# A change to a kernel

A Trainium2 kernel in raw Bass. Each change is traced through the code before it is run; then its result is given, and at the end why.

## The inputs

From the reference program:

~~~python
kernel_name = 'mk_adaln_d1_jaxref_r8_85358e'
_drawn_inputs = setup_inputs
def setup_inputs(seed: int=0):
    np.random.seed(seed)
    _w = jnp.asarray
    def _L0_attn_setup():
        import jax, jax.numpy as jnp
        import numpy as np
        B, T, D = (4, 256, 128)
        key = jax.random.key(seed)
        kx, kq, kk, kv = jax.random.split(key, 4)
        scale = 1.0 / np.sqrt(D)
        return {'x': jax.random.normal(kx, (B, T, D), dtype=jnp.float32), 'Wq': jax.random.normal(kq, (D, D), dtype=jnp.float32) * scale, 'Wk': jax.random.normal(kk, (D, D), dtype=jnp.float32) * scale, 'Wv': jax.random.normal(kv, (D, D), dtype=jnp.float32) * scale}
    _L0_attn_in = _L0_attn_setup()
    def _L0_ffn_setup():
        import jax, jax.numpy as jnp
        import numpy as np
        D = 128
        H = 256
        E = 8
        TOP_K = 2
        N_SHARED = 1
        B, S = (2, 128)
        key = jax.random.key(seed)
        ks = jax.random.split(key, 12)
        sc = 0.02
        return {'hidden': jax.random.normal(ks[0], (B, S, D), jnp.float32), 'router_w': jax.random.normal(ks[1], (D, E), jnp.float32) * sc, 'router_b': jnp.zeros((E,), jnp.float32), 'sw1': jax.random.normal(ks[2], (D, H), jnp.float32) * sc, 'sb1': jnp.zeros((H,), jnp.float32), 'sw2': jax.random.normal(ks[3], (H, D), jnp.float32) * sc, 'sb2': jnp.zeros((D,), jnp.float32), 'rw1': jax.random.normal(ks[4], (E, D, H), jnp.float32) * sc, 'rb1': jnp.zeros((E, H), jnp.float32), 'rw2': jax.random.normal(ks[5], (E, H, D), jnp.float32) * sc, 'rb2': jnp.zeros((E, D), jnp.float32)}
    _L0_ffn_in = _L0_ffn_setup()
    _L0_c = _w((lambda *s: np.random.randn(*s).astype(np.float32) * 0.05)(4, 128))
    _L0_wmod = _w((lambda *s: np.random.randn(*s).astype(np.float32) * 0.05)(128, 6 * 128) * 128 ** (-0.5))
    _d = {'L0_attn_x': _L0_attn_in['x'], 'L0_attn_Wq': _L0_attn_in['Wq'], 'L0_attn_Wk': _L0_attn_in['Wk'], 'L0_attn_Wv': _L0_attn_in['Wv'], 'L0_ffn_router_w': _L0_ffn_in['router_w'], 'L0_ffn_router_b': _L0_ffn_in['router_b'], 'L0_ffn_sw1': _L0_ffn_in['sw1'], 'L0_ffn_sb1': _L0_ffn_in['sb1'], 'L0_ffn_sw2': _L0_ffn_in['sw2'], 'L0_ffn_sb2': _L0_ffn_in['sb2'], 'L0_ffn_rw1': _L0_ffn_in['rw1'], 'L0_ffn_rb1': _L0_ffn_in['rb1'], 'L0_ffn_rw2': _L0_ffn_in['rw2'], 'L0_ffn_rb2': _L0_ffn_in['rb2'], 'L0_c': _L0_c, 'L0_wmod': _L0_wmod}
    _x0 = _d['L0_attn_x']
    _d['L0_attn_x'] = jax.random.normal(jax.random.fold_in(jax.random.key(seed), 1), (4, 512, 128), dtype=_x0.dtype)
    del _x0
    return _d
def setup_inputs(seed=0):
    import zlib
    import numpy as np
    out = dict(_drawn_inputs(seed))
    spreads = {'L0_ffn_router_b': (0.0, 0.8),
     'L0_ffn_sb1': (0.0, 0.8),
     'L0_ffn_sb2': (0.0, 0.287),
     'L0_ffn_rb1': (0.0, 0.8),
     'L0_ffn_rb2': (0.0, 0.8)}
    factors = {'L0_ffn_router_w': 8.0,
     'L0_ffn_sw1': 6.067,
     'L0_ffn_sw2': 5.556,
     'L0_ffn_rw1': 8.0,
     'L0_ffn_rw2': 8.0}
    for name, (base, spread) in spreads.items():
        noise = np.random.default_rng([zlib.crc32(name.encode()), seed]).standard_normal(out[name].shape)
        drawn = base * np.exp(spread * noise) if base else spread * noise
        out[name] = jnp.asarray(drawn.astype(out[name].dtype))
    for name, factor in factors.items():
        out[name] = (out[name] * factor).astype(out[name].dtype)
    return out
~~~

## The kernel

This version passes the check below. Parts that the changes do not touch are left out, as marked.

~~~python
import concourse.bass as bass
from concourse import mybir
from contextlib import ExitStack
import math
F32 = mybir.dt.float32
F32R = mybir.dt.float32r
ALU = mybir.AluOpType
ACT = mybir.ActivationFunctionType
AX = mybir.AxisListType
P = 128
EPS = 1e-5
def adaln_attention_moe(nc, x, early, late, router_b, w1, w2, rb2, out):
    B, S, D = x.shape
    T = S // P
    E = rb2.shape[0]
    NE = E + 1
    HC = w1.shape[2] // P
    NK = NE * HC
    assert D == P and S == 512 and w1.shape[1] == NE
    SCALE = float(D) ** -0.5
    HB = 2
    HT = T // HB
    U = B * HB
    KW = 64 + E
    WHOLE = 96
    H2_LATE = ((B - 2, 3), (B - 1, 9))
    LOGITS_LATE = ((B - 3, 0), (B - 2, 5), (B - 1, 12))
    AHEAD = 4
    ASIDES = (1, 1, 0, 1, 1, 2, 1, 2, 1, 1, 1, 2, 0, 4)
    ROUTE_STEPS = 18
    ROUTE_AT = (6, 0)
    WT_AT = (13, 12)
    with ExitStack() as ctx:
        def sb(name, shape, dt=F32):
            return ctx.enter_context(nc.sbuf_tensor(name, shape, dt))
        def sem(name):
            return ctx.enter_context(nc.semaphore(name))
        def full(t):
            return t.bitcast(F32)
# ... lines 40 to 47 left out
        router_w = late_sb[:, o:o + E]; o += E
        b1 = late_sb[:, o:o + NK].rearrange("p (e c) -> p e c", c=HC); o += NK
        sb2 = late_sb[:, o:o + 1]
        rb_sb = sb("rb_sb", [P, E])
# ... lines 52 to 57 left out
        euler = sb("euler", [P, T, E])
        w_sb = sb("w_sb", [P, 2 * NE * HC * P])
        w1_sb = w_sb[:, 0:NE * HC * P].rearrange("p (e n) -> p e n", e=NE)
        w2_sb = w_sb[:, NE * HC * P:].rearrange("p (e n) -> p e n", e=NE)
        w1_hi = sb("w1_hi", [P, NE, HC * P], F32R)
        w1_lo = sb("w1_lo", [P, NE, HC * P], F32R)
        w2_hi = sb("w2_hi", [P, NE, HC * D], F32R)
        w2_lo = sb("w2_lo", [P, NE, HC * D], F32R)
        silu_e = sb("silu_e", [P, B])
        silu_d = sb("silu_d", [P, B])
        silu_r = sb("silu_r", [P, B])
        silu_s = sb("silu_s", [P, B])
        SA, CA, SB, CB, GA, GB = range(6)
        IN_WMOD = (0, 1, 3, 4, 2, 5)
# ... lines 72 to 99 left out
        n_hi = sb("n_hi", [P, 2, T, D], F32R)
        n_lo = sb("n_lo", [P, 2, T, D], F32R)
        ht_hi = sb("ht_hi", [P, 2, S], F32R)
        ht_lo = sb("ht_lo", [P, 2, S], F32R)
        q_hi = sb("q_hi", [P, 2, S], F32R)
        q_lo = sb("q_lo", [P, 2, S], F32R)
        nmax = sb("nmax", [P, B, T])
        rsum = sb("rsum", [P, B, T])
        rinv = sb("rinv", [P, B, T])
        n_mid = sb("n_mid", [P, T, D])
        p_sb = sb("p_sb", [P, T, S])
        pt_hi = sb("pt_hi", [P, HB, T, HT * P], F32R)
        pt_lo = sb("pt_lo", [P, HB, T, HT * P], F32R)
        ct_hi = sb("ct_hi", [P, HT * P], F32R)
        ct_lo = sb("ct_lo", [P, HT * P], F32R)
        n2_sb = sb("n2_sb", [P, T, D])
        lg = sb("lg", [P, B, T, E])
        lmax = sb("lmax", [P, B, T])
        le = sb("le", [P, B, T, E])
        ex = sb("ex", [P, B, T, E])
        es = sb("es", [P, T])
        er = sb("er", [P, T])
        pr = sb("pr", [P, T, E])
        pr_left = sb("pr_left", [P, T, E])
        top = sb("top", [P, T])
        is_top = sb("is_top", [P, T, E])
        first_of = sb("first_of", [P, T])
        chosen = sb("chosen", [P, 2, T, E])
        wt = sb("wt", [P, T, E])
        wst = sb("wst", [P, T, WHOLE + E])
        wt_t = sb("wt_t", [KW, 2, S], F32R)
        wt_rows = sb("wt_rows", [WHOLE + E, 2, S])
        wb_even = sb("wb_even", [P, E, S])
        wb = (wb_even, w_sb[:, 0:E * S].rearrange("p (e s) -> p e s", e=E))
        wt_dram = nc.dram_tensor("wt_dram", [B, E, S], F32).ap()
        h2 = sb("h2", [P, 2, S])
        h2_hi = sb("h2_hi", [P, B, S], F32R)
        h2_lo = sb("h2_lo", [P, B, S], F32R)
        SL = 4
        act_sb = p_sb
        t_sb = nh_sb[:].rearrange("p a t d -> p a (t d)")
        t_hi = pt_hi[:].rearrange("p a k q -> p (a k q)").rearrange("p (a s) -> p a s", a=SL)
        t_lo = pt_lo[:].rearrange("p a k q -> p (a k q)").rearrange("p (a s) -> p a s", a=SL)
        out_sb = x_sb[:, 0:2]
        y_sb = x_sb[:, 2:4].rearrange("p b t d -> p b (t d)")
        bank = [ctx.enter_context(nc.psum_tensor(f"bank{i}", [P, 512], F32)) for i in range(8)]
        s_ps, t_ps = bank[0:2], bank[2:4]
        a_ps, q_ps, c_ps, o_ps = bank[4:8]
        hid_ps = bank[0:AHEAD]
        acc_ps = bank[6:8]
        y_last_ps = (a_ps, q_ps)
        early_in = sem("early_in")
        x_in = [sem(f"x_in{b}") for b in range(B)]
        late_in = sem("late_in")
        small_in = sem("small_in")
        w1_in = sem("w1_in")
        w2_in = sem("w2_in")
        stored = [sem(f"stored{i}") for i in range(2)]
        stored_last = sem("stored_last")
        consts_ready = sem("consts_ready")
        silu_exp_ready = sem("silu_exp_ready")
        silu_steps = sem("silu_steps")
        modulation_mm = sem("modulation_mm")
        cols_ready = sem("cols_ready")
        cols1_ready = sem("cols1_ready")
        g_cols_steps = sem("g_cols_steps")
        wv_ga_ready = sem("wv_ga_ready")
# ... lines 167 to 196 left out
        row_max_ready = sem("row_max_ready")
        probs_ready = sem("probs_ready")
        p_transposed = sem("p_transposed")
        pt_hi_ready = sem("pt_hi_ready")
        pt_lo_ready = sem("pt_lo_ready")
        context_ready = sem("context_ready")
        ct_hi_ready = sem("ct_hi_ready")
        ct_lo_ready = sem("ct_lo_ready")
        attention_ready = sem("attention_ready")
        rinv_ready = sem("rinv_ready")
        x1_ready = sem("x1_ready")
        stats2_ready = sem("stats2_ready")
        mean_var2_ready = sem("mean_var2_ready")
        var_eps2_ready = sem("var_eps2_ready")
        rstd2_ready = sem("rstd2_ready")
        n2_ready = sem("n2_ready")
        n2_transposed = sem("n2_transposed")
        h2_ready = sem("h2_ready")
        h2_hi_ready = sem("h2_hi_ready")
        h2_lo_ready = sem("h2_lo_ready")
        router_mm = sem("router_mm")
        logits_ready = sem("logits_ready")
        route_steps_done = sem("route_steps_done")
        router_exp_ready = sem("router_exp_ready")
        logit_max_ready = sem("logit_max_ready")
        logits_less_max_ready = sem("logits_less_max_ready")
        wst_ready = sem("wst_ready")
        wst_transposed = sem("wst_transposed")
        wt_rows_ready = sem("wt_rows_ready")
        wt_t_ready = sem("wt_t_ready")
        hidden_ready = sem("hidden_ready")
        gelu_ready = sem("gelu_ready")
        wt_stored = sem("wt_stored")
        wb_in = {e: sem(f"wb_in{e}") for e in range(1, NE)}
        weighed_ready = sem("weighed_ready")
        t_hi_ready = sem("t_hi_ready")
        t_lo_ready = sem("t_lo_ready")
        accumulated = sem("accumulated")
        y_ready = sem("y_ready")
        y_transposed = sem("y_transposed")
        out_ready = sem("out_ready")
        block = ctx.enter_context(nc.Block())
        def q_pieces(b):
            return ((q_ps[:, 0:P], slice(0, P)), (c_ps[:, P:S], slice(P, S))) if b == 0 else ((q_ps[:], slice(0, S)),)
        def q_count(b, n):
            return b + 1 + (n if b == 0 else 1)
        def weighed(K):
            b, k = divmod(K, NK)
            return b * (NK - HC) + max(0, k + 1 - HC)
        @block.sync
        def _(sp):
            def load_x(b):
                sp.dma_start(x_sb[:, b], x[b].rearrange("(p t) d -> p t d", t=T)).then_inc(x_in[b], 16)
            load_x(0)
            sp.dma_start(early_sb[:], early).then_inc(early_in, 16)
            sp.dma_start(late_sb[:], late).then_inc(late_in, 16)
            for b in range(1, B):
                load_x(b)
            sp.dma_start(w1_sb, w1).then_inc(w1_in, 16)
            sp.dma_start(w2_sb, w2).then_inc(w2_in, 16)
            sp.wait_ge(consts_ready, 6)
            for q in (0, 32, 64):
                sp.dma_start(rb2_sb[q:q + E, :], rb2).then_inc(small_in, 16)
            sp.dma_start(rb_sb[:], router_b.to_broadcast([P, E])).then_inc(small_in, 16)
            def spread_weights(b):
                sp.wait_ge(wt_rows_ready, b + 1)
                sp.dma_start(wt_dram[b], wt_rows[WHOLE:WHOLE + E, b % 2]).then_inc(wt_stored, 16)
                sp.wait_ge(wt_stored, 16 * (b + 1))
                if b == 1:
                    sp.wait_ge(w_lo_ready, NE)
                for e in range(1, NE):
                    if b:
                        sp.wait_ge(wb_in[e], 16 * b)
                    if b >= 2:
                        sp.wait_ge(weighed_ready, (b - 1) * (NK - HC) - (NE - 1 - e) * HC)
                    sp.dma_start(wb[b % 2][:, e - 1], wt_dram[b, e - 1:e].to_broadcast([P, S])).then_inc(wb_in[e], 16)
            def store(b):
                sp.wait_ge(out_ready, b + 1)
                sp.dma_start(out[b].rearrange("(p t) d -> p t d", t=T), out_sb[:, b % 2]).then_inc(stored[b % 2], 16)
            def store_half(h):
                ts = slice(h * HT, (h + 1) * HT)
                sp.wait_ge(out_ready, B + h)
                sp.dma_start(out[B - 1].rearrange("(p t) d -> p t d", t=T)[:, ts], out_sb[:, (B - 1) % 2, ts]).then_inc(stored_last, 16)
            for b in range(B):
                spread_weights(b)
                if b:
                    store(b - 1)
            for h in range(HB):
                store_half(h)
            for i in range(2):
                sp.wait_ge(stored[i], 16 * ((B - i) // 2))
            sp.wait_ge(stored_last, 16 * HB)
        @block.gpsimd
        def _(pool):
            pool.memset(half[:], -0.5).then_inc(consts_ready, 1)
            pool.memset(ident[:], 0.0).then_inc(consts_ready, 1)
            for e in range(E):
                i = pool.memset(order[:, e:e + 1], float(E - e))
            i.then_inc(consts_ready, 1)
            pool.memset(wst[:], 0.0).then_inc(consts_ready, 1)
            pool.memset(rb2_sb[:], 0.0).then_inc(consts_ready, 1)
            pool.memset(euler[:], math.e).then_inc(consts_ready, 1)
            pool.wait_ge(consts_ready, 6)
            pool.affine_select(out=ident[:], in_=ident[:], compare_op=ALU.not_equal, fill=1.0, base=0,
                               pattern=[[-1, P]], channel_multiplier=1).then_inc(consts_ready, 1)
            def rsqrt_var(n, b, ves, rss):
                pool.wait_ge(ves, b + 1)
                pool.tensor_tensor(rstd[:, n, b], ve[:, n, b], half[:], ALU.pow).then_inc(rss, 1)
                pool.wait_ge(rss, b + 1)
            def norm1(b):
                rsqrt_var(0, b, var_eps1_ready, rstd1_ready)
                if b < 2:
                    return
                normalise(0, b, x_sb, (n_transposed, n_hi_ready, n_lo_ready), b - 1, n_sb[:, b % 2], n_ready)
            def normalise(n, b, src, readers, read, dst, done):
                pool.tensor_tensor(n_mid[:], src[:, b], mv[:, n, b, :, 0:1].to_broadcast([P, T, D]), ALU.subtract).then_inc(centred, 1)
                pool.wait_ge(centred, b - 1 if n == 0 else b + B - 1)
                for reader in readers:
                    pool.wait_ge(reader, read)
                pool.tensor_tensor(dst, n_mid[:], rstd[:, n, b, :, None].to_broadcast([P, T, D]), ALU.mult).then_inc(done, 1)
            def norm2(b):
                rsqrt_var(1, b, var_eps2_ready, rstd2_ready)
                normalise(1, b, x1_sb, (n2_transposed,), b, n2_sb[:], n2_ready)
            def n_split_lo(b):
                pool.wait_ge(n_hi_ready, b + 1)
                pool.wait_ge(n_ready, b + 1)
                if b >= 2:
                    pool.wait_ge(context_ready, HB * (b - 1))
                pool.tensor_tensor(n_lo[:, b % 2], n_sb[:, b % 2], full(n_hi[:, b % 2]), ALU.subtract).then_inc(n_lo_ready, 1)
            def add_vrow(b):
                pool.wait_ge(vrow_ready, 1)
                pool.wait_ge(n_ready, b + 1)
                pool.tensor_tensor(x_sb[:, b], x_sb[:, b], vrow[:, b:b + 1].to_broadcast([P, T, D]), ALU.add).then_inc(vrow_added, 1)
            def router_exp(b):
                pool.wait_ge(logits_less_max_ready, b + 1)
                pool.tensor_tensor(ex[:, b], euler[:], le[:, b], ALU.pow).then_inc(router_exp_ready, 1)
            def h2_split_lo(b):
                pool.wait_ge(h2_hi_ready, b + 1)
                pool.tensor_tensor(h2_lo[:, b], h2[:, b % 2], full(h2_hi[:, b]), ALU.subtract).then_inc(h2_lo_ready, 1)
            def weights_lo(e):
                pool.wait_ge(w_hi_ready, e + 1)
                pool.tensor_tensor(w1_lo[:, e], w1_sb[:, e], full(w1_hi[:, e]), ALU.subtract)
                pool.tensor_tensor(w2_lo[:, e], w2_sb[:, e], full(w2_hi[:, e]), ALU.subtract).then_inc(w_lo_ready, 1)
            norm1(0)
            norm1(1)
            n_split_lo(0)
            pool.wait_ge(late_in, 16)
            pool.wait_ge(g_cols_steps, 4)
            pool.tensor_tensor(wv_ga[:], wv[:, None].to_broadcast([P, B, D]), ga[:, :, None].to_broadcast([P, B, D]),
                               ALU.mult).then_inc(wv_ga_ready, 1)
            for u in range(U):
                b, first = u // HB, u % HB == 0
                if first and b:
                    add_vrow(b - 1)
                    if u == 2:
                        pool.wait_ge(wvg_hi_ready, 1)
                        pool.tensor_tensor(wvg_lo[:], wvg[:], full(wvg_hi[:]), ALU.subtract).then_inc(wvg_lo_ready, 1)
                    n_split_lo(b)
                if u == U - 1:
                    h2_split_lo(0)
                if not first and b + 2 < B:
                    norm1(b + 2)
                if u == 1:
                    pool.wait_ge(wvt_ga_ready, 1)
                    pool.wait_ge(cols1_ready, 1)
                    pool.tensor_tensor(wvg[:], wvt_ga[:], ca1[:, :, None].to_broadcast([P, B, D]), ALU.mult).then_inc(wvg_ready, 1)
                if not first and b >= 2:
                    norm2(b - 2)
                if u >= 3:
                    for e in range(NE * (u - 3) // (U - 3), NE * (u - 2) // (U - 3)):
                        weights_lo(e)
            add_vrow(B - 1)
            norm2(B - 2)
            router_exp(1)
            norm2(B - 1)
            h2_split_lo(1)
            for b in range(2, B):
                h2_split_lo(b)
                router_exp(b)
        @block.scalar
        def _(act):
            act.wait_ge(early_in, 16)
            act.activation(silu_e[:], c_t, ACT.Exp, scale=-1.0).then_inc(silu_exp_ready, 1)
            def n_split_hi(b):
                act.wait_ge(n_ready, b + 1)
                if b >= 2:
                    act.wait_ge(context_ready, HB * (b - 1))
                    act.wait_ge(n_lo_ready, b - 1)
                act.activation(n_hi[:, b % 2], n_sb[:, b % 2], ACT.Copy).then_inc(n_hi_ready, 1)
            def ht_make(b):
                act.wait_ge(n_transposed, b + 1)
                if b == 0:
                    act.wait_ge(cols1_ready, 1)
                else:
                    act.wait_ge(ht_lo_ready, b)
                    act.wait_ge(ht_hi_ready, b)
                act.activation(ht, a_ps[:], ACT.Identity, scale=ca1[:, b:b + 1], bias=cols[:, SA, b:b + 1]).then_inc(ht_ready, 1)
                act.wait_ge(ht_ready, b + 1)
                if b >= 2:
                    act.wait_ge(scores_ready, T * (b - 1))
                    act.wait_ge(ht_lo_ready, b - 1)
                act.activation(ht_hi[:, b % 2], ht, ACT.Copy).then_inc(ht_hi_ready, 1)
            def q_split_hi(b):
                if b >= 2:
                    act.wait_ge(scores_ready, T * (b - 1))
                    act.wait_ge(q_lo_ready, b)
                for n, (ps, cs) in enumerate(q_pieces(b)):
                    act.wait_ge(q_ready, q_count(b, n))
                    act.activation(q_hi[:, b % 2, cs], ps, ACT.Copy).then_inc(q_hi_ready, 1)
            def exps(n):
                b, t = divmod(n, T)
                act.wait_ge(row_max_ready, n + 1)
                if b:
                    act.wait_ge(p_transposed, n - T + 1)
                act.activation(p_sb[:, t], s_ps[n % 2][:], ACT.Exp, bias=nmax[:, b, t:t + 1],
                               accum_out=rsum[:, b, t:t + 1]).then_inc(probs_ready, 1)
            def pt_split_hi(n):
                u, i = divmod(n, HT)
                act.wait_ge(p_transposed, n + 1)
                if u >= 2:
                    act.wait_ge(context_ready, u - 1)
                    act.wait_ge(pt_lo_ready, HT * (u - 1))
                act.activation(pt_hi[:, u % 2, :, i * P:(i + 1) * P], t_ps[n % 2][:].rearrange("p (k q) -> p k q", k=T),
                               ACT.Copy).then_inc(pt_hi_ready, 1)
            def c_split_hi(u):
                act.wait_ge(context_ready, u + 1)
                if u:
                    act.wait_ge(attention_ready, u)
                    act.wait_ge(ct_lo_ready, u)
                act.activation(ct_hi[:], c_ps[:, 0:HT * P], ACT.Copy).then_inc(ct_hi_ready, 1)
            def h2_make(b):
                act.wait_ge(n2_transposed, b + 1)
                act.wait_ge(cols1_ready, 2)
                if b >= 2:
                    act.wait_ge(h2_lo_ready, b - 1)
                    act.wait_ge(router_mm, b - 1)
                act.activation(h2[:, b % 2], a_ps[:], ACT.Identity, scale=cb1[:, b:b + 1], bias=cols[:, SB, b:b + 1]).then_inc(h2_ready, 1)
                act.wait_ge(h2_ready, b + 1)
                act.activation(h2_hi[:, b], h2[:, b % 2], ACT.Copy).then_inc(h2_hi_ready, 1)
            def weights_hi(e):
                if e == 0:
                    act.wait_ge(w1_in, 16)
                    act.wait_ge(w2_in, 16)
                act.activation(w1_hi[:, e], w1_sb[:, e], ACT.Copy)
                act.activation(w2_hi[:, e], w2_sb[:, e], ACT.Copy).then_inc(w_hi_ready, 1)
            def router_exp(b):
                act.wait_ge(logits_less_max_ready, b + 1)
                act.activation(ex[:, b], le[:, b], ACT.Exp).then_inc(router_exp_ready, 1)
# ... lines 445 to 448 left out
            for u in range(U + 1):
                b, first = u // HB, u % HB == 0
                for i in range(HT):
# ... lines 452 to 463 left out
                    if i == 0 and u == U - 1:
                        router_exp(0)
                if u >= 2:
                    c_split_hi(u - 2)
# ... lines 468 to 473 left out
                if u == 1:
                    act.wait_ge(wvg_ready, 1)
                    act.activation(wvg_hi[:], wvg[:], ACT.Copy).then_inc(wvg_hi_ready, 1)
                if 2 <= u < U:
                    for e in range(NE * (u - 2) // (U - 2), NE * (u - 1) // (U - 2)):
                        weights_hi(e)
            def gelus(K):
                b, k = divmod(K, NK)
                act.wait_ge(hidden_ready, K + 1)
                if K >= SL:
                    if (K - SL) % NK < HC:
                        act.wait_ge(t_hi_ready, K - SL + 1)
                        act.wait_ge(t_lo_ready, K - SL + 1)
                    else:
                        act.wait_ge(weighed_ready, weighed(K - SL))
                act.activation(act_sb[:, K % SL], hid_ps[K % AHEAD][:], ACT.Gelu, bias=b1[:, k // HC, k % HC:k % HC + 1]).then_inc(gelu_ready, 1)
            def split_hi(K):
                k = K % NK
                if k < HC:
                    act.wait_ge(gelu_ready, K + 1)
                else:
                    act.wait_ge(weighed_ready, weighed(K))
                if K % 2 == 0 and K < SL:
                    act.wait_ge(context_ready, U - 1 + K // 2)
                if K >= SL:
                    act.wait_ge(accumulated, K - SL + 1)
                    act.wait_ge(t_lo_ready, K - SL + 1)
                src = act_sb if k < HC else t_sb
                act.activation(t_hi[:, K % SL], src[:, K % SL], ACT.Copy).then_inc(t_hi_ready, 1)
            def weight_rows(b):
                act.wait_ge(wst_transposed, b + 1)
                if b >= 2:
                    act.wait_ge(wt_stored, 16 * (b - 1))
                act.activation(wt_rows[WHOLE:, b % 2], a_ps[WHOLE:WHOLE + E, :], ACT.Copy).then_inc(wt_rows_ready, 1)
            def y_evac(b, cs=slice(0, S)):
                act.wait_ge(accumulated, (b + 1) * NK)
                if b >= 2:
                    act.wait_ge(y_transposed, b - 1)
                act.activation(y_sb[:, b % 2, cs], acc_ps[b % 2][:, cs], ACT.Identity, scale=gb[:, b:b + 1],
                               bias=gbb2[:, b:b + 1]).then_inc(y_ready, 1)
            gelus(0)
            h2_make(1)
            gelus(1)
            c_split_hi(U - 1)
            for K in range(B * NK):
                b, k = divmod(K, NK)
                if 2 <= K + 1 < B * NK:
                    gelus(K + 1)
                for late, when in H2_LATE:
                    if K == when + 2:
                        h2_make(late)
                split_hi(K)
                if K == 0:
                    weight_rows(0)
                if b + 1 < B and k == WT_AT[b > 0] + 2:
                    weight_rows(b + 1)
                if b and k == 2:
                    y_evac(b - 1)
            for h in range(HB):
                y_evac(B - 1, slice(h * HT * P, (h + 1) * HT * P))
        @block.vector
        def _(dve):
            def layer_stats(n, b, src, sts, t0, t1):
                for t in range(t0, t1):
                    i = dve.bn_stats(stats[:, n, b, t], src[:, b, t])
                i.then_inc(sts, 1)
            def layer_mean_var(n, b, sts, mvs, ves):
                dve.wait_ge(sts, (b + 1) * (1 if n == 0 else HB))
                for t in range(T):
                    i = dve.bn_aggr(mv[:, n, b, t], stats[:, n, b, t])
                i.then_inc(mvs, 1)
                dve.wait_ge(mvs, b + 1)
                dve.tensor_scalar(ve[:, n, b], mv[:, n, b, :, 1], EPS, None, ALU.add).then_inc(ves, 1)
            def stats1(b):
                dve.wait_ge(x_in[b], 16)
                layer_stats(0, b, x_sb, stats1_ready, 0, T)
                layer_mean_var(0, b, stats1_ready, mean_var1_ready, var_eps1_ready)
            def norm1(b, t0, t1):
                dve.wait_ge(rstd1_ready, b + 1)
                for t in range(t0, t1):
                    i = dve.tensor_scalar(n_sb[:, b, t], x_sb[:, b, t], mv[:, 0, b, t, 0:1], rstd[:, 0, b, t:t + 1],
                                          ALU.subtract, ALU.mult)
                if t1 == T:
                    i.then_inc(n_ready, 1)
            def ht_split_lo(b):
                dve.wait_ge(ht_hi_ready, b + 1)
                if b >= 2:
                    dve.wait_ge(scores_ready, T * (b - 1))
                dve.tensor_tensor(ht_lo[:, b % 2], ht, full(ht_hi[:, b % 2]), ALU.subtract).then_inc(ht_lo_ready, 1)
            def q_split_lo(b, n=0):
                ps, cs = q_pieces(b)[n]
                dve.wait_ge(q_hi_ready, q_count(b, n))
                if b >= 2:
                    dve.wait_ge(scores_ready, T * (b - 1))
                dve.tensor_tensor(q_lo[:, b % 2, cs], ps, full(q_hi[:, b % 2, cs]), ALU.subtract).then_inc(q_lo_ready, 1)
            def row_max(n):
                dve.wait_ge(scores_ready, n + 1)
                dve.tensor_reduce(nmax[:, n // T, n % T:n % T + 1], s_ps[n % 2][:], AX.X, ALU.max, negate=True).then_inc(row_max_ready, 1)
            def pt_split_lo(n):
                u, i = divmod(n, HT)
                dve.wait_ge(pt_hi_ready, n + 1)
                if u >= 2:
                    dve.wait_ge(context_ready, u - 1)
                dve.tensor_tensor(pt_lo[:, u % 2, :, i * P:(i + 1) * P], t_ps[n % 2][:].rearrange("p (k q) -> p k q", k=T),
                                  full(pt_hi[:, u % 2, :, i * P:(i + 1) * P]), ALU.subtract).then_inc(pt_lo_ready, 1)
            def c_split_lo(u):
                dve.wait_ge(ct_hi_ready, u + 1)
                if u:
                    dve.wait_ge(attention_ready, u)
                dve.tensor_tensor(ct_lo[:], c_ps[:, 0:HT * P], full(ct_hi[:]), ALU.subtract).then_inc(ct_lo_ready, 1)
            def row_sums(u):
                b, t0 = u // HB, HT * (u % HB)
                dve.wait_ge(probs_ready, HT * (u + 1))
                dve.reciprocal(rinv[:, b, t0:t0 + HT], rsum[:, b, t0:t0 + HT]).then_inc(rinv_ready, 1)
            def residual(u):
                b, t0 = u // HB, HT * (u % HB)
                dve.wait_ge(rinv_ready, u + 1)
                dve.wait_ge(attention_ready, u + 1)
                dve.wait_ge(vrow_added, b + 1)
                for t in range(t0, t0 + HT):
                    i = dve.scalar_tensor_tensor(x1_sb[:, b, t], o_ps[:, (t - t0) * D:(t - t0 + 1) * D], rinv[:, b, t:t + 1],
                                                 x_sb[:, b, t], ALU.mult, ALU.add)
                i.then_inc(x1_ready, 1)
            def stats2(u):
                b, t0 = u // HB, HT * (u % HB)
                dve.wait_ge(x1_ready, u + 1)
                layer_stats(1, b, x1_sb, stats2_ready, t0, t0 + HT)
                if u % HB == HB - 1:
                    layer_mean_var(1, b, stats2_ready, mean_var2_ready, var_eps2_ready)
            def router_logits(b):
                dve.wait_ge(router_mm, b + 1)
                if b == 0:
                    dve.wait_ge(small_in, 64)
                dve.tensor_tensor(lg[:, b], (o_ps if b else q_ps)[:, 0:T * E].rearrange("p (t e) -> p t e", t=T),
                                  rb_sb[:, None, :].to_broadcast([P, T, E]), ALU.add).then_inc(logits_ready, 1)
                dve.wait_ge(logits_ready, b + 1)
                dve.tensor_reduce(lmax[:, b], lg[:, b], AX.X, ALU.max).then_inc(logit_max_ready, 1)
                dve.wait_ge(logit_max_ready, b + 1)
                dve.tensor_tensor(le[:, b], lg[:, b], lmax[:, b, :, None].to_broadcast([P, T, E]), ALU.subtract).then_inc(logits_less_max_ready, 1)
            def router_steps(b):
                count = [ROUTE_STEPS * b]
                def step(make, *args):
                    if count[0]:
                        dve.wait_ge(route_steps_done, count[0])
                    make(*args).then_inc(route_steps_done, 1)
                    count[0] += 1
                def by_token(a):
                    return a[:, :, None].to_broadcast([P, T, E])
                dve.wait_ge(router_exp_ready, b + 1)
                step(dve.tensor_reduce, es[:], ex[:, b], AX.X, ALU.add)
                yield
                step(dve.reciprocal, er[:], es[:])
                yield
                step(dve.tensor_tensor, pr[:], ex[:, b], by_token(er), ALU.mult)
                yield
                for n, left in enumerate((pr, pr_left)):
# ... lines 630 to 632 left out
                    yield
                    step(dve.tensor_tensor, is_top[:], is_top[:], order[:, None].to_broadcast([P, T, E]), ALU.mult)
                    yield
                    step(dve.tensor_reduce, first_of[:], is_top[:], AX.X, ALU.max)
# ... lines 637 to 639 left out
                    if n == 0:
                        step(dve.scalar_tensor_tensor, pr_left[:], chosen[:, 0], -2.0, pr[:], ALU.mult, ALU.add)
                        yield
                step(dve.tensor_tensor, chosen[:, 0], chosen[:, 0], chosen[:, 1], ALU.add)
                yield
                step(dve.tensor_tensor, wt[:], chosen[:, 0], pr[:], ALU.mult)
                yield
                if b:
# ... lines 648 to 650 left out
                dve.tensor_copy(wst[:, :, 64:64 + E].bitcast(F32R), wt[:])
                step(dve.tensor_copy, wst[:, :, WHOLE:WHOLE + E], wt[:])
                assert count[0] == ROUTE_STEPS * (b + 1)
                dve.tensor_tensor(wst[:, :, 32:32 + E].bitcast(F32R), wt[:], wst[:, :, 0:E], ALU.subtract).then_inc(wst_ready, 1)
                yield
            def weights_t(b):
                dve.wait_ge(wt_rows_ready, b + 1)
                if b >= 2:
                    dve.wait_ge(accumulated, (b - 1) * NK)
                dve.tensor_copy(wt_t[:, b % 2], a_ps[0:KW, :]).then_inc(wt_t_ready, 1)
            stats1(0)
            dve.wait_ge(silu_exp_ready, 1)
            dve.tensor_scalar(silu_d[:], silu_e[:], 1.0, None, ALU.add).then_inc(silu_steps, 1)
            dve.wait_ge(silu_steps, 1)
            dve.reciprocal(silu_r[:], silu_d[:]).then_inc(silu_steps, 1)
            dve.wait_ge(silu_steps, 2)
            dve.tensor_tensor(silu_s[:], silu_r[:], c_t, ALU.mult).then_inc(silu_steps, 1)
            norm1(0, 0, T)
            dve.wait_ge(modulation_mm, 1)
            dve.tensor_copy(cols[:, SA:CA + 1], t_ps[0][:, 0:2 * B].rearrange("p (m b) -> p m b", m=2)).then_inc(cols_ready, 1)
            dve.wait_ge(cols_ready, 1)
            dve.tensor_scalar(ca1[:], cols[:, CA], 1.0, None, ALU.add).then_inc(cols1_ready, 1)
            stats1(1)
            dve.wait_ge(g_ready, 1)
            dve.tensor_scalar(g_f[:], q_ps[:, 0:D], SCALE, None, ALU.mult).then_inc(g_split_steps, 1)
            dve.wait_ge(g_split_steps, 1)
            dve.tensor_copy(g_hi[:], g_f[:]).then_inc(g_split_steps, 1)
# ... lines 678 to 683 left out
            dve.wait_ge(cols_ready, 2)
            dve.tensor_scalar(g_sign[:], cols[:, GA:GB + 1], 0.0, 2.0, ALU.is_ge, ALU.mult).then_inc(g_cols_steps, 1)
            dve.tensor_scalar(cb1[:], cols[:, CB], 1.0, None, ALU.add).then_inc(cols1_ready, 1)
            norm1(1, 1, 2)
            dve.wait_ge(g_cols_steps, 1)
            dve.tensor_scalar(g_unit[:], g_sign[:], -1.0, None, ALU.add).then_inc(g_cols_steps, 1)
            norm1(1, 2, 3)
            dve.wait_ge(g_cols_steps, 2)
            dve.tensor_tensor(g_abs[:], g_unit[:], cols[:, GA:GB + 1], ALU.mult).then_inc(g_cols_steps, 1)
            norm1(1, 3, T)
            dve.wait_ge(g_cols_steps, 3)
            dve.scalar_tensor_tensor(g_cols[:], g_abs[:], 0.25, g_unit[:], ALU.max, ALU.mult).then_inc(g_cols_steps, 1)
            q_split_lo(0, 0)
            dve.wait_ge(x_in[2], 16)
            layer_stats(0, 2, x_sb, stats1_ready, 0, T)
            q_split_lo(0, 1)
            dve.tensor_copy(sa_c[:], cols[:, SA, :, None].to_broadcast([P, B, P])).then_inc(sa_c_ready, 1)
            dve.wait_ge(g_cols_steps, 4)
            dve.tensor_scalar(gbb2[:], gb, sb2, None, ALU.mult).then_inc(g_cols_steps, 1)
            layer_mean_var(0, 2, stats1_ready, mean_var1_ready, var_eps1_ready)
            def set_up(u):
                if u == 0:
                    ht_split_lo(1)
                if u == 5:
                    dve.wait_ge(small_in, 64)
                    dve.tensor_copy(rb2_hi[:], rb2_sb[:]).then_inc(rb2_steps, 1)
                    dve.wait_ge(rb2_steps, 1)
                    dve.tensor_copy(rb2_st[0:64], full(rb2_hi[0:64]))
                    dve.tensor_tensor(rb2_st[64:KW], rb2_sb[64:KW], full(rb2_hi[64:KW]), ALU.subtract).then_inc(rb2_steps, 1)
            route = router_steps(0)
            asides = iter(ASIDES)
            def aside(u):
                if u >= U - 1:
                    for _ in range(next(asides)):
                        next(route)
            for u in range(U + 1):
                b, first = u // HB, u % HB == 0
                if u < U:
# ... lines 722 to 729 left out
                    aside(u)
                else:
                    stats2(u - 4)
                    row_sums(u - 3)
# ... lines 734 to 736 left out
                    pt_split_lo(HT * (u - 1))
                    aside(u)
                    if first and b < B - 1:
                        ht_split_lo(b + 1)
                    pt_split_lo(HT * (u - 1) + 1)
                    aside(u)
                if u >= 3:
                    residual(u - 3)
                    aside(u)
                if u >= 2:
                    c_split_lo(u - 2)
                    aside(u)
                if not first and b + 3 < B:
                    stats1(b + 3)
                if u < U:
                    set_up(u)
                aside(u)
            stats2(U - 3)
            row_sums(U - 2)
            aside(U)
            row_sums(U - 1)
            aside(U)
            residual(U - 2)
            aside(U)
            c_split_lo(U - 1)
            residual(U - 1)
            def weigh(K):
                b, k = divmod(K, NK)
                if k < HC:
                    return
                e = k // HC
                dve.wait_ge(gelu_ready, K + 1)
                dve.wait_ge(wb_in[e], 16 * (b + 1))
                if K >= SL:
                    dve.wait_ge(t_hi_ready, K - SL + 1)
                    dve.wait_ge(t_lo_ready, K - SL + 1)
                dve.tensor_tensor(t_sb[:, K % SL], act_sb[:, K % SL], wb[b % 2][:, e - 1], ALU.mult).then_inc(weighed_ready, 1)
            def split_lo(K):
                k = K % NK
                dve.wait_ge(t_hi_ready, K + 1)
                if K >= SL:
                    dve.wait_ge(accumulated, K - SL + 1)
                src = act_sb if k < HC else t_sb
                dve.tensor_tensor(t_lo[:, K % SL], src[:, K % SL], full(t_hi[:, K % SL]), ALU.subtract).then_inc(t_lo_ready, 1)
            def output(b):
                dve.wait_ge(y_transposed, b + 1)
                if b >= 2:
                    dve.wait_ge(stored[b % 2], 16 * (b // 2))
                dve.tensor_tensor(out_sb[:, b % 2].rearrange("p t d -> p (t d)"), a_ps[:],
                                  x1_sb[:, b].rearrange("p t d -> p (t d)"), ALU.add).then_inc(out_ready, 1)
            def output_half(h):
                ts = slice(h * HT, (h + 1) * HT)
                dve.wait_ge(y_transposed, B + h)
                if h == 0 and B > 2:
                    dve.wait_ge(stored[(B - 1) % 2], 16 * ((B - 1) // 2))
                dve.tensor_tensor(out_sb[:, (B - 1) % 2, ts], y_last_ps[h][:, 0:HT * P].rearrange("p (t d) -> p t d", t=HT),
                                  x1_sb[:, B - 1, ts], ALU.add).then_inc(out_ready, 1)
            for K in range(B * NK):
                b, k = divmod(K, NK)
                if K == HC - 1:
                    split_lo(K)
                    stats2(U - 2)
                    stats2(U - 1)
                if K + 1 < B * NK:
                    weigh(K + 1)
                if b + 1 < B:
                    if k == ROUTE_AT[b > 0]:
                        route = router_steps(b + 1)
                    if k >= ROUTE_AT[b > 0]:
                        next(route, None)
                if K != HC - 1:
                    split_lo(K)
                if K == HC:
                    weights_t(0)
                for late, when in LOGITS_LATE:
                    if K == when + 1:
                        router_logits(late)
                if b + 1 < B:
                    if k >= ROUTE_AT[b > 0] and (b == 0 or k < 5):
                        next(route, None)
                    if b == 0 and k >= ROUTE_AT[0] + 3:
                        next(route, None)
                    if k == WT_AT[b > 0] + 3:
                        weights_t(b + 1)
# ... lines 821 to 825 left out
        def _(pe):
            def product(ps, lhs, rhs, start=True, stop=True):
                pe.matmul(ps, lhs[0], rhs[0], start=start, stop=False)
                pe.matmul(ps, lhs[0], rhs[1], start=False, stop=False)
                return pe.matmul(ps, lhs[1], rhs[0], start=False, stop=stop)
            def n_transposes(b):
                pe.wait_ge(n_ready, b + 1)
                if b == 0:
                    pe.wait_ge(consts_ready, 7)
                else:
                    pe.wait_ge(ht_ready, b)
                for t in range(T):
                    i = pe.transpose(a_ps[:, t * P:(t + 1) * P], n_sb[:, b % 2, t], ident[:])
                i.then_inc(n_transposed, 1)
            def q_project(b):
                pe.wait_ge(ht_hi_ready, b + 1)
                pe.wait_ge(ht_lo_ready, b + 1)
                if b == 0:
                    pe.wait_ge(g_split_steps, 3)
                else:
                    pe.wait_ge(q_lo_ready, b + 1)
                for ps, cs in q_pieces(b):
                    i = product(ps, (g_hi[:], g_lo[:]), (ht_hi[:, b % 2, cs], ht_lo[:, b % 2, cs])).then_inc(q_ready, 1)
            def scores(n):
                b, t = divmod(n, T)
                if t == 0 or n == 1:
                    pe.wait_ge(q_hi_ready, b + 1 + (n > 0))
                    pe.wait_ge(q_lo_ready, b + 1 + (n > 0))
                if n >= 2:
                    pe.wait_ge(probs_ready, n - 1)
                cs = slice(t * P, (t + 1) * P)
                product(s_ps[n % 2][:], (q_hi[:, b % 2, cs], q_lo[:, b % 2, cs]), (ht_hi[:, b % 2], ht_lo[:, b % 2])).then_inc(scores_ready, 1)
            def p_transposes(n):
                pe.wait_ge(probs_ready, n + 1)
                if n >= 2:
                    pe.wait_ge(pt_lo_ready, n - 1)
                else:
                    pe.wait_ge(cols_ready, n + 1)
                for k in range(T):
                    i = pe.transpose(t_ps[n % 2][:, k * P:(k + 1) * P], p_sb[:, n % T, k * P:(k + 1) * P], ident[:])
                i.then_inc(p_transposed, 1)
            def context(u):
# ... lines 868 to 871 left out
                if u:
                    pe.wait_ge(ct_lo_ready, u)
                else:
                    pe.wait_ge(vrow_ready, 1)
                for k in range(T):
# ... lines 877 to 879 left out
            def project_out(u):
                b = u // HB
                pe.wait_ge(ct_lo_ready, u + 1)
                if u == 0:
                    pe.wait_ge(wvg_lo_ready, 1)
                else:
                    pe.wait_ge(x1_ready, u)
                for t in range(HT):
                    cs = slice(t * P, (t + 1) * P)
                    i = product(o_ps[:, t * D:(t + 1) * D], (ct_hi[:, cs], ct_lo[:, cs]), (wvg_hi[:, b], wvg_lo[:, b]))
                i.then_inc(attention_ready, 1)
            def n2_transposes(b):
                pe.wait_ge(n2_ready, b + 1)
                pe.wait_ge(ht_ready, B)
                if b:
                    pe.wait_ge(h2_ready, b)
                if b >= 2:
                    pe.wait_ge(wt_t_ready, 1)
                for t in range(T):
                    i = pe.transpose(a_ps[:, t * P:(t + 1) * P], n2_sb[:, t], ident[:])
                i.then_inc(n2_transposed, 1)
            def router(b):
                pe.wait_ge(h2_ready, b + 1)
                if b == 0:
                    pe.wait_ge(q_lo_ready, B + 1)
                if b:
                    pe.wait_ge(x1_ready, U)
                    pe.wait_ge(logits_ready, b)
                for t in range(T):
                    i = pe.matmul((o_ps if b else q_ps)[:, t * E:(t + 1) * E], h2[:, b % 2, t * P:(t + 1) * P], router_w, start=True, stop=True)
                i.then_inc(router_mm, 1)
            def w_transposes(b):
                pe.wait_ge(wst_ready, b + 1)
                pe.wait_ge(h2_ready, B - 2 if b == 0 else B)
                if b:
                    pe.wait_ge(wt_t_ready, b)
                if b >= 2:
                    pe.wait_ge(out_ready, b - 1)
                for t in range(T):
                    i = pe.transpose(a_ps[0:WHOLE + E, t * P:(t + 1) * P], wst[:, t], ident[:])
                i.then_inc(wst_transposed, 1)
            def modulation(ps, parts):
                for n, m in enumerate(parts):
                    i = pe.matmul(ps[:, n * B:(n + 1) * B], wmod[:, IN_WMOD[m]], silu_s[:], start=True, stop=True)
                i.then_inc(modulation_mm, 1)
# ... lines 925 to 962 left out
            def hidden(K):
                b, k = divmod(K, NK)
                e, c = divmod(k, HC)
                if k == 0:
                    pe.wait_ge(h2_hi_ready, b + 1)
# ... lines 968 to 972 left out
                elif K < AHEAD:
                    pe.wait_ge(pt_lo_ready, T * B - 3 + K)
                else:
                    pe.wait_ge(gelu_ready, K - AHEAD + 1)
                cs = slice(c * P, (c + 1) * P)
                product(hid_ps[K % AHEAD][:], (w1_hi[:, e, cs], w1_lo[:, e, cs]), (h2_hi[:, b], h2_lo[:, b])).then_inc(hidden_ready, 1)
            def accumulate(K):
                b, k = divmod(K, NK)
                e, c = divmod(k, HC)
                if K == 0:
                    pe.wait_ge(ct_lo_ready, U)
# ... lines 984 to 989 left out
                cs = slice(c * D, (c + 1) * D)
                i = product(acc_ps[b % 2][:], (w2_hi[:, e, cs], w2_lo[:, e, cs]), (t_hi[:, K % SL], t_lo[:, K % SL]),
                            start=(k == 0), stop=(k == NK - 1))
                i.then_inc(accumulated, 1)
            def expert_bias(b):
                pe.wait_ge(wt_t_ready, b + 1)
                if b == 0:
                    pe.wait_ge(rb2_steps, 2)
                pe.matmul(acc_ps[b % 2][:], rb2_st[:], wt_t[:, b % 2], start=False, stop=False)
            def y_transposes(b):
                pe.wait_ge(y_ready, b + 1)
                pe.wait_ge(wt_t_ready, min(b + 2, B))
                if b:
                    pe.wait_ge(out_ready, b)
                for t in range(T):
                    i = pe.transpose(a_ps[:, t * P:(t + 1) * P], y_sb[:, b % 2, t * P:(t + 1) * P], ident[:])
                i.then_inc(y_transposed, 1)
            def y_transposes_half(h):
                pe.wait_ge(y_ready, B + h)
                pe.wait_ge(out_ready, B - 1)
                pe.wait_ge(logits_ready, B)
                for t in range(HT):
                    n = h * HT + t
                    i = pe.transpose(y_last_ps[h][:, t * P:(t + 1) * P], y_sb[:, (B - 1) % 2, n * P:(n + 1) * P], ident[:])
                i.then_inc(y_transposed, 1)
# ... lines 1015 to 1022 left out
            hidden(3)
            for K in range(B * NK):
                b, k = divmod(K, NK)
                n = K + AHEAD
                if n < B * NK:
                    hidden(n)
                if b + 1 < B and k == WT_AT[b > 0]:
# ... lines 1030 to 1043 left out
def kernel(L0_attn_x, L0_attn_Wq, L0_attn_Wk, L0_attn_Wv, L0_ffn_router_w, L0_ffn_router_b, L0_ffn_sw1, L0_ffn_sb1,
# ... lines 1045 to 1049 left out
    E, D, H = f(L0_ffn_rw1).shape
    hc = H // P
    w1 = np.concatenate([f(L0_ffn_sw1)[None], f(L0_ffn_rw1)]).transpose(1, 0, 2)
    w2 = np.concatenate([f(L0_ffn_sw2)[None], f(L0_ffn_rw2)]).reshape(E + 1, hc, P, D).transpose(2, 0, 1, 3)
    b1 = np.concatenate([f(L0_ffn_sb1)[None], f(L0_ffn_rb1)]).reshape(E + 1, hc, P).transpose(2, 0, 1)
    early = np.concatenate([f(L0_c).T, f(L0_wmod)], axis=1)
    late = np.concatenate([f(L0_attn_Wq), f(L0_attn_Wk), f(L0_attn_Wv), f(L0_ffn_router_w),
                           b1.reshape(P, -1), f(L0_ffn_sb2)[:, None]], axis=1)
    arrays = {
        "x": f(L0_attn_x), "early": early, "late": late, "router_b": f(L0_ffn_router_b)[None],
        "w1": w1, "w2": w2.reshape(P, E + 1, hc * D), "rb2": f(L0_ffn_rb2),
    }
    arrays = {k: np.ascontiguousarray(v) for k, v in arrays.items()}
    nc = bacc.Bacc("TRN2", target_bir_lowering=False, num_devices=1)
    args = [nc.dram_tensor(n, a.shape, mybir.dt.from_np(a.dtype), kind="ExternalInput").ap() for n, a in arrays.items()]
    out = nc.dram_tensor("out", arrays["x"].shape, F32, kind="ExternalOutput").ap()
# ... lines 1066 to 1069 left out
~~~

## The check

Each version is built for the chip and then run in the instruction-level simulator with its race detector on. The run must end, and the outputs must be finite and agree with the reference within bounds. A version can fail by a data race, a semaphore race, a deadlock, NaN or inf, wrong values, a read of memory that it has not written, or a refusal by the build. The simulator fills memory that was never written with NaN and refuses most reads of bytes that still belong to an earlier tile.

## Change 1, to the kernel above

~~~diff
--- before.py
+++ after.py
@@ -129,9 +129,8 @@
         wst = sb("wst", [P, T, WHOLE + E])
         wt_t = sb("wt_t", [KW, 2, S], F32R)
         wt_rows = sb("wt_rows", [WHOLE + E, 2, S])
-        wb_even = sb("wb_even", [P, E, S])
-        wb = (wb_even, w_sb[:, 0:E * S].rearrange("p (e s) -> p e s", e=E))
-        wt_dram = nc.dram_tensor("wt_dram", [B, E, S], F32).ap()
+        wb = sb("wb", [P, E, S])
+        wt_line = w_sb[0:1, 0:E * S].rearrange("p (e s) -> p e s", e=E)
         h2 = sb("h2", [P, 2, S])
         h2_hi = sb("h2_hi", [P, B, S], F32R)
         h2_lo = sb("h2_lo", [P, B, S], F32R)
@@ -226,8 +225,8 @@
         wt_t_ready = sem("wt_t_ready")
         hidden_ready = sem("hidden_ready")
         gelu_ready = sem("gelu_ready")
-        wt_stored = sem("wt_stored")
-        wb_in = {e: sem(f"wb_in{e}") for e in range(1, NE)}
+        wt_moved = sem("wt_moved")
+        wb_ready = sem("wb_ready")
         weighed_ready = sem("weighed_ready")
         t_hi_ready = sem("t_hi_ready")
         t_lo_ready = sem("t_lo_ready")
@@ -258,18 +257,13 @@
             for q in (0, 32, 64):
                 sp.dma_start(rb2_sb[q:q + E, :], rb2).then_inc(small_in, 16)
             sp.dma_start(rb_sb[:], router_b.to_broadcast([P, E])).then_inc(small_in, 16)
-            def spread_weights(b):
+            def move_rows(b):
                 sp.wait_ge(wt_rows_ready, b + 1)
-                sp.dma_start(wt_dram[b], wt_rows[WHOLE:WHOLE + E, b % 2]).then_inc(wt_stored, 16)
-                sp.wait_ge(wt_stored, 16 * (b + 1))
-                if b == 1:
+                if b == 0:
                     sp.wait_ge(w_lo_ready, NE)
-                for e in range(1, NE):
-                    if b:
-                        sp.wait_ge(wb_in[e], 16 * b)
-                    if b >= 2:
-                        sp.wait_ge(weighed_ready, (b - 1) * (NK - HC) - (NE - 1 - e) * HC)
-                    sp.dma_start(wb[b % 2][:, e - 1], wt_dram[b, e - 1:e].to_broadcast([P, S])).then_inc(wb_in[e], 16)
+                else:
+                    sp.wait_ge(wb_ready, b * E)
+                sp.dma_start(wt_line, wt_rows[WHOLE:WHOLE + E, b % 2][None]).then_inc(wt_moved, 16)
             def store(b):
                 sp.wait_ge(out_ready, b + 1)
                 sp.dma_start(out[b].rearrange("(p t) d -> p t d", t=T), out_sb[:, b % 2]).then_inc(stored[b % 2], 16)
@@ -278,7 +272,7 @@
                 sp.wait_ge(out_ready, B + h)
                 sp.dma_start(out[B - 1].rearrange("(p t) d -> p t d", t=T)[:, ts], out_sb[:, (B - 1) % 2, ts]).then_inc(stored_last, 16)
             for b in range(B):
-                spread_weights(b)
+                move_rows(b)
                 if b:
                     store(b - 1)
             for h in range(HB):
@@ -366,13 +360,28 @@
                     for e in range(NE * (u - 3) // (U - 3), NE * (u - 2) // (U - 3)):
                         weights_lo(e)
             add_vrow(B - 1)
+            def spread_weights(b, e0, e1):
+                pool.wait_ge(wt_moved, 16 * (b + 1))
+                for e in range(e0, e1):
+                    if b:
+                        pool.wait_ge(weighed_ready, b * (NK - HC) - (NE - 1 - e) * HC)
+                    pool.partition_broadcast(wb[:, e - 1], wt_line[:, e - 1]).then_inc(wb_ready, 1)
             norm2(B - 2)
+            h2_split_lo(1)
+            spread_weights(0, 1, 3)
             router_exp(1)
+            spread_weights(0, 3, 5)
             norm2(B - 1)
-            h2_split_lo(1)
+            spread_weights(0, 5, 6)
+            h2_split_lo(2)
+            router_exp(2)
+            spread_weights(0, 6, NE)
+            h2_split_lo(3)
+            spread_weights(1, 1, 3)
+            router_exp(3)
+            spread_weights(1, 3, NE)
             for b in range(2, B):
-                h2_split_lo(b)
-                router_exp(b)
+                spread_weights(b, 1, NE)
         @block.scalar
         def _(act):
             act.wait_ge(early_in, 16)
@@ -503,7 +512,7 @@
             def weight_rows(b):
                 act.wait_ge(wst_transposed, b + 1)
                 if b >= 2:
-                    act.wait_ge(wt_stored, 16 * (b - 1))
+                    act.wait_ge(wt_moved, 16 * (b - 1))
                 act.activation(wt_rows[WHOLE:, b % 2], a_ps[WHOLE:WHOLE + E, :], ACT.Copy).then_inc(wt_rows_ready, 1)
             def y_evac(b, cs=slice(0, S)):
                 act.wait_ge(accumulated, (b + 1) * NK)
@@ -766,11 +775,11 @@
                     return
                 e = k // HC
                 dve.wait_ge(gelu_ready, K + 1)
-                dve.wait_ge(wb_in[e], 16 * (b + 1))
+                dve.wait_ge(wb_ready, b * E + e)
                 if K >= SL:
                     dve.wait_ge(t_hi_ready, K - SL + 1)
                     dve.wait_ge(t_lo_ready, K - SL + 1)
-                dve.tensor_tensor(t_sb[:, K % SL], act_sb[:, K % SL], wb[b % 2][:, e - 1], ALU.mult).then_inc(weighed_ready, 1)
+                dve.tensor_tensor(t_sb[:, K % SL], act_sb[:, K % SL], wb[:, e - 1], ALU.mult).then_inc(weighed_ready, 1)
             def split_lo(K):
                 k = K % NK
                 dve.wait_ge(t_hi_ready, K + 1)
~~~

### Trace

1. Hunks in diff order.
 - Buffers: `wb` becomes one tile `[P, E, S]` in place of `wb_even` plus the `w_sb` view. `wt_line` is a view of partition 0 of `w_sb`, and `wt_dram` goes.
 - Semaphores: `wt_moved` and `wb_ready` replace `wt_stored` and `wb_in[e]`.
 - Sync queue: `move_rows(b)` is one SBUF-to-SBUF DMA; the loop calls it where `spread_weights` was called.
 - GpSimd tail: `spread_weights(b, e0, e1)` with `partition_broadcast`, woven between `norm2`, `h2_split_lo` and `router_exp`.
 - ScalarE: `weight_rows` waits `wt_moved`.
 - VectorE: `weigh` waits `wb_ready` and reads `wb[:, e - 1]`.

2. Sizes. `wb` has the shape of the removed `wb_even`, 8*512*4 = 16384 bytes per partition, so there is no growth. `w_sb` holds 2*9*2*128 = 4608 floats per partition and `wt_line` uses 0..4095, crossing both `w1_sb` (0..2303) and `w2_sb` (2304..4607). Does the first DMA overwrite weights still to be read? At b=0 it waits `w_lo_ready, NE`. The ninth increment follows `weights_lo(8)`, and each of those waits `w_hi_ready, e + 1`, so the ScalarE readings come earlier too. `weights_lo` covers all nine experts for u=3..7 (0, 1, 3, 5, 7, 9), before the GpSimd tail. The overwrite is ordered. The earlier guard at b=1 moved to b=0 because the alias is now used from batch 0.

3. Who writes the DMA source? `weight_rows(b)` writes `wt_rows[96:104, b%2]` and increments `wt_rows_ready`; `move_rows` waits b+1. Reuse at b=2 waits `wt_moved` 16, and at b=3 waits 32, which are the completions of moves 0 and 1. Only one move is in flight: move 1 waits `wb_ready` 8, reached only after broadcasts that waited for `wt_moved` 16. The Trainium skill's warning about shared DMA counts does not bite.

4. Does `wt_rows[WHOLE:WHOLE + E, b % 2][None]` address eight partitions? Shapes agree: `[1, 8, 512]` on both sides. The destination has one partition and eight 512-float runs. The source has a leading dim of count 1, then a dim of 8 that steps one 1024-float row. The Trainium skill (DMA page) warns that an SBUF-side pattern whose non-leading dim steps whole partitions mis-addresses. Taken literally, row 1 would come from partition 96 past the end of the `wt_rows` row, possibly from `wb` before its first write. Against this, the count-1 dim takes no step, and the first dim that moves is the partition dim of an ordinary slice. If the unit dim is dropped, the operand is simply `[8 partitions, 512]`. The skill does not say how a leading unit dim is carried. This remains an open risk.

5. Is the broadcast legal and complete? `wt_line[:, e - 1]` is `[1, 512]` at partition 0; `wb[:, e - 1]` is `[128, 512]`, both fp32 in SBUF, so GpSimd's lack of PSUM access is not involved. The skill assigns cross-partition work to GpSimd, though it does not describe this instruction. Expert row e-1 lands at index e-1, which `weigh` reads for expert e. Consecutive GpSimd instructions are not a barrier between cores, but each broadcast reads DMA data behind `wt_moved` and writes a slice distinct within its batch; no later GpSimd instruction reads `wb`.

6. Counts with E=8, HC=2, NK=18, NK-HC=16. `wb_ready` is incremented only by GpSimd, in order e=1..8 per batch.
 - First: `weigh(2)` has e=1 and waits 1.
 - Middle: K=20, b=1, e=1 waits 9. The producer first waits `weighed_ready` 16-14 = 2, meaning both batch 0 weighings of expert 1 have finished reading.
 - Last: b=3, e=8 waits 32; the producer waits 48-0 = 48, all of batch 2.
 Overwrite and read are closed in both directions. `move_rows(b)` waits b*8, so every reading of the old `wt_line` has completed.

7. Can the GpSimd tail deadlock in batch 0? Before its first broadcast it does `norm2(2)` and `h2_split_lo(1)`. The first needs `stats2(5)`, issued by VectorE before its expert loop, and `n2_transposed` 2. The second needs `h2_make(1)`, issued by ScalarE before its loop. The broadcast then needs `weight_rows(0)` at ScalarE K=0, which rests on router 0 and `w_transposes(0)` with `h2_ready` 2. None of this needs `wb_ready`. `n2_transposes(2)` waits `wt_t_ready` 1, so it stands after the batch 0 weight transpose.

8. VectorE then runs K=1: both `stats2` calls, `weigh(2)` on the first broadcast, then `router_logits(1)`. GpSimd offers e=1 and e=2 before `router_exp(1)`, so `weigh(2)` does not wait behind logits that follow it. `weigh(6)` at K=5 needs e=3, after `router_exp(1)`, whose logits came at K=1. Expert 5 at K=9 needs `norm2(3)`: its statistics came at K=1, and `n2_transposed` 3 feeds `h2_make(2)` at ScalarE K=5. Expert 6 at K=11 needs `h2_split_lo(2)` and `router_exp(2)`, whose logits come at VectorE K=6. No cycle appears. The exact PE placements are left out.

9. Next batches. `h2_split_lo(3)` needs `h2_make(3)` at ScalarE K=11, which waits `h2_lo_ready` 2, already supplied by `h2_split_lo(1)`. Batch 1 broadcasts need `weight_rows(1)` at K=15 and are first used by `weigh(20)` at K=19. Could `router_exp(3)`, now behind two batch 1 broadcasts, stall? Its logits come at K=13, and its consumer is the batch 3 route starting at K=36. `router_exp(2)` precedes its consumer at K=18.

10. Sync queue: move 1, store 0, move 2, store 1, move 3. Store 0 needs `out_ready` 1 from batch 0 output; move 2 needs `weight_rows(2)` at K=32 and `wb_ready` 16. Of the weighings, those broadcasts need only batch 0's. Batch 2 first uses `wb` in `weigh(38)`. Move 3 needs `wb_ready` 24, which rests on batch 1 weighings, and is used from `weigh(56)`. Progress continues. The final waits on `stored` are unchanged.

11. Weighing: synchronisation, values and slot reuse all close on printed lines. The riskiest new access is the source of the row-move DMA in step 4. Its ordering is closed by `sp.wait_ge(wt_rows_ready, b + 1)`, and its addressing is sound if the unit dim is only a shape label. Were it not, a read of unwritten bytes would be met first, then wrong values. The forecast is a pass, with that addressing as the main doubt.

Verdict before the run: it passes the check (chance of passing: 62 in 100).

### Result

The version was refused by the build.

~~~text
ValueError: I-67: neuron-cc cannot compile the DMA traced at kernel.py:266. Its source access pattern on wt_rows is [[1, 1], [1024, 8], [1, 512]] ([step, count] in elements, after Bass reshaped it to match the other side), starting at element 98304. Dim 0 has a step of 1, but dim 0 on SB visits partitions, which are 1024 elements apart in this tensor. To stay inside one partition, make that partition dim 0 with a count of 1 and put the steps in later dims, for example tile[p : p + 1, :].rearrange("o (a b) -> o a b", b=...). To visit several partitions, step a multiple of 1024 elements, or issue one DMA for each step of dim 0.
  line 1076, in kernel: r = run_bass_kernel_spmd(nc, [arrays], core_ids=[0])
~~~

## Trying a fix

Step 4 found it: the `[None]` in `move_rows` yields `[[1, 1], [1024, 8], [1, 512]]` on `wt_rows`, whose dim 0 steps 1 while partitions lie 1024 elements apart. The start, 98304, is partition 96. Each row needs its own DMA, and both kinds of `wt_moved` wait must count eight.

~~~diff
--- before.py
+++ after.py
@@ -264,5 +264,6 @@
                 else:
                     sp.wait_ge(wb_ready, b * E)
-                sp.dma_start(wt_line, wt_rows[WHOLE:WHOLE + E, b % 2][None]).then_inc(wt_moved, 16)
+                for e in range(E):
+                    sp.dma_start(wt_line[:, e], wt_rows[WHOLE + e:WHOLE + e + 1, b % 2]).then_inc(wt_moved, 16)
             def store(b):
                 sp.wait_ge(out_ready, b + 1)
@@ -362,5 +363,5 @@
             add_vrow(B - 1)
             def spread_weights(b, e0, e1):
-                pool.wait_ge(wt_moved, 16 * (b + 1))
+                pool.wait_ge(wt_moved, 16 * E * (b + 1))
                 for e in range(e0, e1):
                     if b:
@@ -513,5 +514,5 @@
                 act.wait_ge(wst_transposed, b + 1)
                 if b >= 2:
-                    act.wait_ge(wt_moved, 16 * (b - 1))
+                    act.wait_ge(wt_moved, 16 * E * (b - 1))
                 act.activation(wt_rows[WHOLE:, b % 2], a_ps[WHOLE:WHOLE + E, :], ACT.Copy).then_inc(wt_rows_ready, 1)
             def y_evac(b, cs=slice(0, S)):
~~~

Both sides of every DMA now have shape `[1, 512]` inside one partition. `wt_moved` rises by 128 per batch, to 512; both waits count whole batches, and `wb_ready` holds the next batch's moves behind all eight broadcasts, so no partial count passes. No buffer grows. The remaining risks are `partition_broadcast` itself and a deadlock among left-out tensor-engine lines, which the build error may have hidden; a pass is likelier than not. Chance of passing: 80 in 100.

The patched version passed the check.

The pass confirms that eight one-row DMAs with both `wt_moved` waits at 128 per batch cure the addressing, and that the woven GpSimd order and `partition_broadcast` hold in the check; the patched version was not run on a chip. The three hunks ran together, so none is proven alone. Given up is the single DMA per batch. Even the first broadcast waits for all eight rows. No other printed line needs the same mend.

## Why change 1 failed

The Trainium skill's DMA page has the rule: on SBUF the partition comes from dim 0 only, and later steps are applied inside that partition's row. Before the change these lines were safe: the rows went to `wt_dram` from the plain slice `wt_rows[WHOLE:WHOLE + E, b % 2]`, whose dim 0 is the partition walk, and came back from DRAM, one row per broadcast DMA.

On a chip. The build refuses this version, so no program exists and nothing reaches a chip.

The trace in hindsight. Step 4 found the right operand, cited the DMA page's warning and worked out the literal reading. It then argued against the warning that "the count-1 dim takes no step", and step 11 called the addressing "sound if the unit dim is only a shape label". That assumption was never tested.

The printed line was enough to write out the pattern with the unit dim kept; that it is kept and not dropped is shown only by the message. The page says such a pattern "Builds and runs"; here the build refused it, so message and page differ on when it is caught, not on the rule. Step 11 also expected a read of unwritten bytes first, where the refusal came.

The order and count arguments of steps 6 to 10 could not be tested in the refused version; the pass of the patched version bears them out. Step 3's "Only one move is in flight" still holds between batches, but in the patched version one move is eight DMAs on one semaphore, so the waits must count all eight.

To carry over. When a DMA reads or writes several SBUF partitions, write out each SBUF side as [step, count] pairs: in an ordinary access pattern the partition walk must be dim 0, and a `[None]` in front pushes it into a later dim. Where the two sides cannot both keep that form, use separate DMAs or do the blocking on the DRAM side.
